# A change to a kernel

A Trainium2 kernel in raw Bass. Each change is traced through the code before it is run; then its result is given, and at the end why.

## The inputs

The reference program's inputs, by name, type and shape:

~~~text
x: float32 [2, 256, 128]
ctx_1024: float32 [2, 512, 128]
mask_BxS2_ff1: float32 [2, 512]
mask_SxS2_bk0: bool [256, 512]
mask_BxS2_ik1: int32 [2, 512]
L0_xattn_w_q: float32 [16, 128, 64]
L0_xattn_w_k: float32 [16, 128, 64]
L0_xattn_w_v: float32 [16, 128, 64]
L0_xattn_w_o: float32 [1024, 128]
L0_xattn_b_o: float32 [128]
L0_ffn_tile_sigs: float32 [8, 128]
L0_ffn_W: float32 [8, 128, 128]
L0_ffn_b: float32 [8, 128]
L1_xattn_Wq: float32 [128, 128]
L1_xattn_Wk: float32 [128, 128]
L1_xattn_Wv: float32 [128, 128]
L1_xattn_Wo: float32 [128, 128]
L1_ffn_Wq: float32 [128, 128]
L1_ffn_bq: float32 [128]
L1_ffn_Wk: float32 [128, 128]
L1_ffn_bk: float32 [128]
L1_ffn_Wv: float32 [128, 128]
L1_ffn_bv: float32 [128]
L1_ffn_Wo: float32 [128, 128]
L1_ffn_bo: float32 [128]
L1_ffn_ln1_g: float32 [128]
L1_ffn_ln1_b: float32 [128]
L1_ffn_ln2_g: float32 [128]
L1_ffn_ln2_b: float32 [128]
L1_ffn_gate_w: float32 [128, 8]
L1_ffn_gate_b: float32 [8]
L1_ffn_W1: float32 [8, 128, 512]
L1_ffn_b1: float32 [8, 512]
L1_ffn_W2: float32 [8, 512, 128]
L1_ffn_b2: float32 [8, 128]
L2_xattn_ln_gamma: float32 [128]
L2_xattn_ln_beta: float32 [128]
L2_xattn_w_q: float32 [128, 1024]
L2_xattn_w_kv: float32 [128, 2048]
L2_xattn_w_out: float32 [1024, 128]
L2_xattn_b_out: float32 [128]
L2_xattn_gate: float32 [1]
L2_ffn_weight: float32 [128, 128]
L2_ffn_bias: float32 [128]
L2_ffn_delta_w: float32 [128, 4]
L2_ffn_delta_act: float32 [1]
L3_xattn_Wq: float32 [128, 128]
L3_xattn_bq: float32 [128]
L3_xattn_Wk: float32 [128, 128]
L3_xattn_bk: float32 [128]
L3_xattn_Wv: float32 [128, 128]
L3_xattn_bv: float32 [128]
L3_ffn_attention_mask: float32 [4, 1, 512, 512]
L3_ffn_position_ids: int32 [4, 512]
L3_ffn_router_w: float32 [128, 1]
L3_ffn_router_b: float32 [1]
L3_ffn_wq: float32 [128, 128]
L3_ffn_wk: float32 [128, 128]
L3_ffn_wv: float32 [128, 128]
L3_ffn_wo: float32 [128, 128]
L3_ffn_w1: float32 [128, 512]
L3_ffn_w2: float32 [512, 128]
L3_ffn_ln1: float32 [128]
L3_ffn_ln2: float32 [128]
~~~

## The kernel

This version passes the check below. Parts that the changes do not touch are left out, as marked.

~~~python
from contextlib import ExitStack
import concourse.bass as bass
from concourse import mybir
F32 = mybir.dt.float32
F16 = mybir.dt.float16
BF16 = mybir.dt.bfloat16
I32 = mybir.dt.int32
U8 = mybir.dt.uint8
ALU = mybir.AluOpType
ACT = mybir.ActivationFunctionType
AX = mybir.AxisListType
P = 128
B, S, D = 2, 256, 128
SK = 512
# ... lines 15 to 21 left out
INNER = H * DH
NPAIR = INNER // P
E = 8
F = 512
NF = F // P
QB = 32
# ... lines 28 to 33 stand in the diff
GS = B * SLOTS
NXW = D + 1 + DN
PI = 3.141592653589793
LN2 = 0.6931471805599453
HPI = 2
UPH = B * 2
# ... lines 40 to 49 left out
L0X = Attention("L0x", H, SK, DH, project=True, mask="zero", scale=1.0 / DH)
L1X = Attention("L1x", H, SK, DN, mask="full")
L1F = Attention("L1f", H, S, DN)
L2X = Attention("L2x", H, SK, DH, project=True, scale=DH ** -0.5)
L3X = Attention("L3x", 1, SK, D, mask="row")
# ... lines 55 to 66 left out
NV = E * NF + len(COLS)
# ... lines 68 to 71 left out
def build(nc, A, out, upto=8):
    with ExitStack() as ctx:
        def sb(name, shape, dt=F32):
            return ctx.enter_context(nc.sbuf_tensor(name, shape, dt))
        named = {}
        def sem(name):
            if name not in named:
                named[name] = ctx.enter_context(nc.semaphore(name.replace(".", "_")))
            return named[name]
        bank = {b: ctx.enter_context(nc.psum_tensor(f"ps{b}", [P, 512], F32))
                for b in ["S0", "S1", "S2", "S3", "T0", "T1", "O", "M"]}
        full = {b: sem(f"full_{b}") for b in bank}
        free = {b: sem(f"free_{b}") for b in bank}
        fills = {b: 0 for b in bank}
        at = {}
        def take(pe, name, b, times=1):
# ... lines 88 to 91 left out
            return bank[b]
        def filled(eng, name, n=0):
            b, k = at[name]
            eng.wait_ge(full[b], k + 1 + n)
            return bank[b]
        def emptied(eng, name, n=0):
            b, k = at[name]
            eng.wait_ge(free[b], k + 1 + n)
        def full_of(name):
            return full[at[name][0]]
        def free_of(name):
            return free[at[name][0]]
# ... lines 104 to 107 left out
        cols = sb("cols", [P, NV])
        short = sb("short", [P, NSHORT])
        one = sb("one", [P, 1])
        minus_half = sb("minus_half", [P, NT])
        heads_of = sb("heads_of", [P, H])
        heads_one = sb("heads_one", [P, H])
        before = sb("before", [P, E, E])
# ... lines 115 to 117 left out
        Amat = sb("Amat", [P, H, D])
        V = sb("V", [P, NC, INNER])
        O = sb("Oall", [P, NT, INNER])
        row_b = V[:, 6, :]
        VNH = ctxTm[:].bitcast(F16)[:, 0:CTX].rearrange("p (k d) -> p k d", k=NC)
# ... lines 123 to 130 stand in the diff
        s3 = O[:, 3, 0:H * GS // 2].rearrange("p (k j) -> p k j", j=GS)
        p3 = Amat[:, 0:4, :].rearrange("p a c -> p (a c)").rearrange("p (k j) -> p k j", j=GS)
        p3T = Amat[0:GS, 8:16, :]
        Ast = [sb(f"Ast{k}", [P, D]) for k in range(2)]
        Qst = [sb(f"Qst{k}", [P, 2 * TOK], F16) for k in range(2)]
        Pb = [sb(f"Pb{k}", [P, SK]) for k in range(4)]
        PT = [sb(f"PT{k}", [P, SK]) for k in range(4)]
        PTH = [PT[k][:].bitcast(F16)[:, 0:SK] for k in range(4)]
        PTL = [PT[k][:].bitcast(F16)[:, SK:2 * SK] for k in range(4)]
        VH = V[:, 0:4, :].rearrange("p a c -> p (a c)").bitcast(F16).rearrange("p (k c) -> p k c", k=NC)
        VL = V[:, 4:8, :].rearrange("p a c -> p (a c)").bitcast(F16).rearrange("p (k c) -> p k c", k=NC)
# ... lines 142 to 147 stand in the diff
        mx = sb("mx", [P, 4])
        nm = sb("nm", [P, 4])
        Z = sb("Z", [P, 2 * UPH])
        rZ = sb("rZ", [P, 2, UPH])
        ln_st = sb("ln_st", [P, NT, 6])
        ln_mv = sb("ln_mv", [P, NT, 2])
        ln_ve = sb("ln_ve", [P, NT])
# ... lines 155 to 160 stand in the diff
        sq = sb("sq", [P, 13, D])
        sqT = sb("sqT", [P, 5, D])
        signs = sb("signs", [E, 2, D])
        signT = sb("signT", [P, E])
        route_b = sb("route_b", [E, D])
# ... lines 166 to 168 left out
        W1 = [sb(f"W1_{k}", [P, F]) for k in range(2)]
        W2 = [sb(f"W2_{k}", [P, NF, D]) for k in range(2)]
# ... lines 171 to 185 left out
        l3w2 = sb("l3w2", [P, NF, D])
# ... lines 187 to 201 left out
        par = sb("par", [P, 2])
# ... lines 203 to 282 left out
        def pe_wide_values(pe, L, parts, banks="S0 S1 S2 S3"):
            names = banks.split()
            pe.wait_ge(sem("ld.L0v"), 16) if L == "L0" else pe.wait_ge(sem("ld.L2"), 2 * 16)
# ... lines 286 to 291 left out
        def pe_attention(pe, a, KT, xT, last_v):
# ... lines 293 to 308 left out
            def proj(h, hh):
                pe.wait_ge(sem(f"{n}.ast"), h + 1)
                reuse(f"{n}.proj", h)
                pe.matmul(bank["M"][:], Ast[hh % 2][:], xT[:], start=True, stop=True).then_inc(full["M"], 1)
# ... lines 313 to 354 left out
            def rounds(i, first, last):
                for j in range(min(UPI, a.units)):
                    if not (last and j + AHEAD >= min(UPI, a.units)):
                        scores(*shift(i, j + AHEAD))
                    turn(i, j)
                    if not (first and j < 2):
                        values(*shift(i, j - 2))
                    if a.project and j % 4 == 1 and not last:
                        proj(i * HPI + j // 4 + 2, j // 4)
# ... lines 364 to 437 left out
            pe_tiles(pe, f"{name}.b", "O", lambda t: ohT[:, t * P:(t + 1) * P], lambda t: rows8[:], D)
        def pe_l1x_kv(pe):
            pe.wait_ge(sem("ld.L1x"), 4 * 16)
# ... lines 441 to 445 left out
            pe_context_kv(pe, "L1x", sqT[:, 1, :], sqT[:, 2, :])
        def pe_l0f(pe):
# ... lines 448 to 450 left out
            pe.wait_ge(sem("L0f.sign"), 1)
            ps = take(pe, "L0f.sigT", "O")
            pe.transpose(ps[:, 0:E], signs[:, 1, :], ident[0:E, 0:E]).then_inc(full["O"], 1)
            pe_ln(pe, "L0f", XN[1])
            emptied(pe, "L0f.sigT")
            emptied(pe, "L0f.xt")
            pe_tiles(pe, "L0f.sc", "M", lambda t: XT[1][:, t * P:(t + 1) * P], lambda t: signT[:], E)
            pe.wait_ge(sem("ld.L0f"), 3 * 16)
            for n in range(2 * NT):
                ps = take(pe, f"L0f.y{n}", f"S{n % 4}")
                half, t = n // NT, n % NT
                pe.matmul(ps[:], XT[1][:, t * P:(t + 1) * P],
                          route_w[:, 4 * half:4 * half + 4, :].rearrange("p e d -> p (e d)"),
                          start=True, stop=True).then_inc(full[f"S{n % 4}"], 1)
            pe_onehot_rows(pe, "L0f", route_b)
        def pe_l1x(pe):
            pe_ln(pe, "L1x", XN[0])
            emptied(pe, "L1x.xt")
            pe_one(pe, "L1x.q", "M", sqT[:, 0, :], XT[0][:])
            pe_attention(pe, L1X, KN, XT[0], ["L1x.v0", "L1x.v1"])
            pe_out(pe, L1X, lambda c: sqT[:, 3, :], 1)
            pe_wide_values(pe, "L2", range(0, 4))
# ... lines 473 to 481 left out
        def pe_l1f(pe):
            pe_ln(pe, "L1f", XN[1])
            emptied(pe, "L1f.xt")
            pe.wait_ge(sem("ld.L1f"), 4 * 16)
            pe_one(pe, "L1f.q", "M", sq[:, 4, :], XT[1][:])
            pe_one(pe, "L1f.k", "S0", sq[:, 5, :], XT[1][:])
            pe_tiles(pe, "L1f.v", "S1", lambda t: XT[1][:, t * P:(t + 1) * P], lambda t: sq[:, 6, :], D)
            pe_attention(pe, L1F, KN, XT[1], ["L1f.v"])
            pe_out(pe, L1F, lambda c: sq[:, 7, :], 1)
            pe_wide_prep(pe, "L2")
            pe_ln(pe, "L1g", XN[0])
            emptied(pe, "L1g.xt")
            pe.wait_ge(sem("ld.moe"), 2 * 16)
            pe_tiles(pe, "L1f.gate", "M", lambda t: XT[0][:, t * P:(t + 1) * P], lambda t: gate_w[:], E)
            pe_wide_values(pe, "L2", range(4, 6), "T0 T1")
            for k in range(NF):
                at[f"moe.h{k}"] = (f"S{k}", fills[f"S{k}"])
                fills[f"S{k}"] += E
            for k in range(2):
                at[f"moe.y{k}"] = (f"T{k}", fills[f"T{k}"])
# ... lines 502 to 522 stand in the diff
                    if not (last and k2 == 1):
                        hidden(i, k2 + 1)
                    outputs(i, k2)
# ... lines 526 to 531 stand in the diff
                rounds(i, False)
            rounds(E // 2 - 1, True)
        def pe_l2x(pe):
            pe_wide_values(pe, "L2", range(6, 2 * NC))
            pe_ln(pe, "L2x", XN[1])
            emptied(pe, "L2x.xt")
            pe_attention(pe, L2X, KW, XT[1], [f"L2.V{v}" for v in range(2 * NC)])
            pe.wait_ge(sem("ld.L2wo"), 16)
            pe_out(pe, L2X, lambda c: bigw[:, 3, c * P:(c + 1) * P], NPAIR)
        def pe_l2f(pe):
            pe.wait_ge(sem("ld.L3x"), 3 * 16)
            pe_context_kv(pe, "L3x", sq[:, 11, :], sq[:, 12, :])
# ... lines 544 to 548 left out
            emptied(pe, "L2f.xt")
            pe_tiles(pe, "L2f.y", "M", lambda t: XT[0][:, t * P:(t + 1) * P], lambda t: sqT[:, 4, :], D)
        def pe_l3x(pe):
            pe_ln(pe, "L3x", XN[1])
            emptied(pe, "L3x.xt")
            pe_one(pe, "L3x.q", "M", sq[:, 10, :], XT[1][:])
            pe_attention(pe, L3X, KN, XT[1], ["L3x.v0", "L3x.v1"])
        def pe_l3f(pe):
            def turned(name, src, b="O", parts=GS):
                ps = take(pe, name, b)
                pe.transpose(ps[:, 0:parts], src, ident[0:parts, 0:parts]).then_inc(full[b], 1)
            pe_ln(pe, "L3f", XN[0])
            emptied(pe, "L3f.xt")
            pe.wait_ge(sem("L3f.rw"), 1)
            pe_one(pe, "L3f.w", "M", rw_all[:], XT[0][:])
# ... lines 564 to 672 left out
        def act_copy(act, name, dst, n=512):
            ps = filled(act, name)
            nc.scalar.copy(dst, ps[:, 0:n]).then_inc(free_of(name), 1)
        def act_high(act, name, dst, bias=None, scale=1.0):
            ps = filled(act, name)
            src = ps[:] if len(dst.shape) == 2 else ps[:].rearrange("p (k d) -> p k d", d=dst.shape[-1])
# ... lines 679 to 684 left out
        def act_wide_prep(act, L):
# ... lines 686 to 688 left out
            for g in range(4):
                ps = filled(act, f"{L}.A{g}")
                nc.scalar.copy(Amat[:, heads(g), :], ps[:].rearrange("p (c d) -> p c d", c=4))\
                    .then_inc(free_of(f"{L}.A{g}"), 1)
# ... lines 693 to 695 left out
        def act_attention(act, a, last_mask=None):
            n = a.name
            def evac(i, j):
                ps = filled(act, f"{n}.T{j % 2}", affine(i, j, UPI, 2))
                if a.shared and j % 2:
                    if not isinstance(i, int) or i * UPI + j >= 4:
                        act.wait_ge(sem(f"{n}.split"), affine(i, j, UPI, 2) - 1)
                    nc.scalar.copy(P32[j // 2 % 2], ps[:]).then_inc(free[f"T{j % 2}"], 1)
                    return
                nc.scalar.copy(PTH[j % 4][:, 0:a.keys], ps[:, 0:a.keys]).then_inc(sem(f"{n}.high"), 1)
            def exps(i, j):
# ... lines 707 to 710 left out
                if not isinstance(i, int) or i * UPI + j >= 4:
                    b, base = at[f"{n}.T{j % 2}"]
                    act.wait_ge(full[b], base + affine(i, j - 4, UPI, 2) + 1)
                if j % UPH == 0 and (not isinstance(i, int) or i * HPI + j // UPH >= 2):
                    emptied(act, f"{n}.O", i * HPI + j // UPH - 2)
                src = Sm[j % 4] if a.mask else bank[f"S{j % 4}"]
                nc.scalar.activation(Pb[j % 4][:, 0:a.keys], src[:, 0:a.keys], ACT.Exp, bias=nm[:, j % 4:j % 4 + 1],
# ... lines 718 to 720 left out
            def proj(h, hh):
                filled(act, f"{n}.proj", h)
                if not isinstance(h, int) or h >= 2:
                    b, base = at[f"{n}.S3"]
                    act.wait_ge(full[b], base + h - 1)
                nc.scalar.mul(Qst[hh % 2][:, 0:TOK], bank["M"][:], a.scale).then_inc(sem(f"{n}.qhigh"), 1)
            def rounds(i, first, last):
                for j in range(min(UPI, a.units)):
                    if not (last and j + 1 >= min(UPI, a.units)):
                        exps(*shift(i, j + 1))
                    evac(i, j)
                    if a.project and j % 4 == 2 and not last:
                        proj(i * HPI + j // 4 + 2, j // 4)
# ... lines 734 to 737 left out
            run(act, a, rounds)
# ... lines 739 to 741 left out
        def act_context_kv(act, name, bias=None):
            for g in range(2):
                act_high(act, f"{name}.k{g}", KN[:, g * 512:(g + 1) * 512], bias)
            if name == "L1x":
                for g in range(2):
                    act_high(act, f"{name}.v{g}", VNH[:, 4 * g:4 * g + 4, :])
        def act_moe(act):
            act_wide_values(act, "L2", range(4, 6))
# ... lines 750 to 761 stand in the diff
                gelus(i, 0)
                gelus(i, 1)
        @block.scalar
        def _(act):
            act_copy(act, "ctxT0", ctxT[:, 0:512])
            act_copy(act, "L0x.xt", XT[0][:])
# ... lines 768 to 771 left out
            act_copy(act, "L1x.wT", sqT[:, 0:4, :].rearrange("p k d -> p (k d)"))
            act_context_kv(act, "L1x")
            if upto >= 2:
                act.wait_ge(sem("ld.L0f"), 3 * 16)
                nc.scalar.sign(signs[:, 1, :], signs[:, 0, :]).then_inc(sem("L0f.sign"), 1)
                act_copy(act, "L0f.xt", XT[1][:])
            if upto >= 3:
                act_copy(act, "L1x.xt", XT[0][:])
                act_high(act, "L1x.q", q16[:, 0:TOK], scale=float(DN) ** -0.5)
                act_attention(act, L1X)
                act_out(act, L1X, 1)
                act_wide_values(act, "L2", range(0, 4))
            if upto >= 4:
                act_copy(act, "L1f.xt", XT[1][:])
                act_high(act, "L1f.k", KN[:, 0:TOK], colp["L1_ffn_bk"])
                act_attention(act, L1F)
                act_out(act, L1F, 1)
                act_wide_prep(act, "L2")
                act_copy(act, "L1g.xt", XT[0][:])
                act_moe(act)
                act_wide_values(act, "L2", range(6, 2 * NC))
                act.wait_ge(sem("L3f.angle"), 1)
                nc.scalar.activation(xw[:, :, D + 1:NXW], ang[:], ACT.Sin).then_inc(sem("L3f.trig"), 1)
            if upto >= 5:
# ... lines 796 to 801 left out
                act_copy(act, "L2x.xt", XT[1][:])
                act_attention(act, L2X)
                act_out(act, L2X, NPAIR)
                act_context_kv(act, "L3x", colp["L3_xattn_bk"])
            if upto >= 6:
                act_copy(act, "L2f.xt", XT[0][:])
            if upto >= 7:
                act_copy(act, "L3x.xt", XT[1][:])
                act_attention(act, L3X)
            if upto >= 8:
                act_copy(act, "L3f.xt", XT[0][:])
# ... lines 813 to 816 left out
                nc.scalar.activation(h3[:].rearrange("p k s -> p (k s)"), ps[:, 0:NF * GS], ACT.Gelu_apprx_tanh)\
                    .then_inc(free_of("L3f.h"), 1)
        @block.vector
        def _(dve):
# ... lines 821 to 823 left out
                ins.then_inc(sem("dve_chain"), 1)
                dve.wait_ge(sem("dve_chain"), chain[0])
            def ln(name, src, dst, meanwhile=()):
                for t in range(NT):
                    ins = dve.bn_stats(ln_st[:, t, :], src[:, t, :])
                link(ins)
# ... lines 830 to 839 stand in the diff
            def copy(name, dst, n=512):
                ps = filled(dve, name)
                dve.tensor_copy(dst, ps[:, 0:n]).then_inc(free_of(name), 1)
            def low(name, dst, high, bias=None, scale=None):
                ps = filled(dve, name)
                dve.wait_ge(sem(f"high_{at[name][0]}"), highs[name])
                src = ps[:] if len(dst.shape) == 2 else ps[:].rearrange("p (k d) -> p k d", d=dst.shape[-1])
                if bias is not None:
                    ins = dve.scalar_tensor_tensor(out=dst, in0=src, scalar=bias, in1=high, op0=ALU.add,
                                                   op1=ALU.subtract)
                elif scale is not None:
                    ins = dve.scalar_tensor_tensor(out=dst, in0=src, scalar=scale, in1=high, op0=ALU.mult,
                                                   op1=ALU.subtract)
                else:
                    ins = dve.tensor_tensor(dst, src, high, ALU.subtract)
                ins.then_inc(free_of(name), 1)
            def halves(high, rest, src):
                link(dve.tensor_copy(high, src))
                return dve.tensor_tensor(rest, src, high, ALU.subtract)
# ... lines 859 to 874 left out
            def attention(a, bias=None):
                n = a.name
                reg = [0]
                def stat(i, j):
                    ps = filled(dve, f"{n}.S{j % 4}", affine(i, j, UPI, 4))
                    if a.mask and (not isinstance(i, int) or i * UPI + j >= 4):
# ... lines 881 to 890 left out
                    else:
                        add = bias(j)
                    dve.memset(small[:, 56 + j % 4:57 + j % 4], 0.0)
                    if a.mask == "full":
                        dve.tensor_tensor_reduce(Sm[j % 4][:, 0:a.keys], ps[:, 0:a.keys], add, -1.0, BIG, ALU.add,
# ... lines 896 to 909 left out
                def evac(i, j):
                    ps = bank[f"T{j % 2}"]
                    dve.wait_ge(sem(f"{n}.high"), (affine(i, j, UPI, 2) if a.shared else i * UPI + j) + 1)
                    dve.tensor_tensor(PTL[j % 4][:, 0:a.keys], ps[:, 0:a.keys], PTH[j % 4][:, 0:a.keys],
                                      ALU.subtract).then_inc(free[f"T{j % 2}"], 1)
# ... lines 915 to 937 left out
                def rounds(i, first, last):
                    for j in range(min(UPI, a.units)):
                        if a.project and j % 4 == 3 and not last:
                            proj(i * HPI + j // 4 + 2, j // 4)
                        end = min(UPI, a.units) if last else j + 4
                        if j + 2 < end:
                            stat(*shift(i, j + 2))
                        if a.mask == "zero":
                            if j + 3 < end:
                                zeros(*shift(i, j + 3))
                            if j + 2 < end:
                                negate(*shift(i, j + 2))
                        head = (i, j // 4 - 1) if j >= 4 else (i - 1, HPI - 1)
                        if j % 4 == 0 and not (first and j == 0):
                            recip(*head)
                        if j % 4 == 1 and not (first and j == 1):
                            norm(*head)
                        if not (a.shared and j % 2):
                            evac(i, j)
# ... lines 957 to 976 left out
            def add_out(name, bias=None):
# ... lines 978 to 980 left out
                dve.tensor_tensor(X[:], X[:], ps[:].rearrange("p (t d) -> p t d", t=NT), ALU.add)\
                    .then_inc(free_of(name), 1)
# ... lines 983 to 993 left out
            def l1x_low(g, k):
                if k == "k":
                    low(f"L1x.k{g}", KN[:, CTX + g * 512:CTX + (g + 1) * 512], KN[:, g * 512:(g + 1) * 512])
                else:
                    low(f"L1x.v{g}", VNL[:, 4 * g:4 * g + 4, :], VNH[:, 4 * g:4 * g + 4, :])
            def l0f():
                ln("L0f", X, XN[1], [lambda: l1x_low(0, "k"), lambda: l1x_low(1, "k")])
                for g in range(2):
                    l1x_low(g, "v")
                copy("vec", cols[:], NV)
                copy("L0f.sigT", signT[:], E)
                copy("L0f.sc", sc8[:].rearrange("p t e -> p (t e)"), NT * E)
                emptied(dve, "L0f.sc")
                choose(sc8, 1)
                dve.tensor_copy(small[:, 0:1], small[:, 62:63]).then_inc(sem("L0f.factors"), 1)
                done = [0] * NT
                for half in range(2):
                    for k in range(4):
                        for t in range(NT):
                            n = half * NT + t
                            if k == 0:
                                filled(dve, f"L0f.y{n}")
                                if half:
                                    emptied(dve, f"L0f.y{t}")
                            else:
                                dve.wait_ge(sem("dve_chain"), done[t])
                            ins = dve.scalar_tensor_tensor(out=X[:, t, :], in0=bank[f"S{t}"][:, k * P:(k + 1) * P],
# ... lines 1021 to 1026 left out
                            else:
                                ins.then_inc(free_of(f"L0f.y{n}"), 1)
                for t in range(NT):
                    emptied(dve, f"L0f.y{NT + t}")
                copy_rows("L0f.cT")
                ps = filled(dve, "L0f.b")
                dve.tensor_tensor(X[:], X[:], ps[:].rearrange("p (t d) -> p t d", t=NT), ALU.add)\
                    .then_inc(free_of("L0f.b"), 1)
                emptied(dve, "L0f.b")
            def copy_rows(name):
                ps = filled(dve, name)
                dve.tensor_copy(ohT[:], ps[0:E, :]).then_inc(free_of(name), 1)
            def l1x():
                ln("L1x", X, XN[0])
                low("L1x.q", q16[:, TOK:2 * TOK], q16[:, 0:TOK], scale=float(DN) ** -0.5)
                dve.tensor_copy(small[:, 0:1], small[:, 62:63]).then_inc(sem("L1x.keys"), 1)
                attention(L1X, lambda j: mask_n[:, j % 2, :])
                add_out("L1x.y")
            def scaled_add(dst, src, gamma, beta, more):
                link(dve.tensor_tensor(tmp[:], src[:], wide(rowp[gamma]), ALU.mult))
                link(dve.tensor_tensor(tmp[:], tmp[:], wide(rowp[beta]), ALU.add))
# ... lines 1048 to 1053 stand in the diff
                    step()
                emptied(dve, "vec")
                ps = filled(dve, "L1f.q")
                link(dve.tensor_scalar(Zt[:], ps[:], colp["L1_ffn_bq"], float(DN) ** -0.5, ALU.add, ALU.mult))
                halves(q16[:, 0:TOK], q16[:, TOK:2 * TOK], Zt[:]).then_inc(free_of("L1f.q"), 1)
                low("L1f.k", KN[:, CTX:CTX + TOK], KN[:, 0:TOK], bias=colp["L1_ffn_bk"])
                ps = filled(dve, "L1f.v")
                link(dve.tensor_tensor(tmp[:], ps[:].rearrange("p (t d) -> p t d", t=NT),
                                       wide(rowp["L1_ffn_bv"]), ALU.add))
                halves(VNH[:, 0:NT, :], VNL[:, 0:NT, :], tmp[:]).then_inc(free_of("L1f.v"), 1)
                dve.tensor_copy(small[:, 0:1], small[:, 62:63]).then_inc(sem("L1f.keys"), 1)
                attention(L1F)
                ps = filled(dve, "L1f.y")
                dve.tensor_tensor(y_sb[:], ps[:].rearrange("p (t d) -> p t d", t=NT), wide(rowp["L1_ffn_bo"]),
                                  ALU.add).then_inc(free_of("L1f.y"), 1)
                emptied(dve, "L1f.y")
# ... lines 1070 to 1075 stand in the diff
                dve.tensor_tensor(sc8[:], ps[:, 0:NT * E].rearrange("p (t e) -> p t e", e=E),
                                  shortp["L1_ffn_gate_b"].unsqueeze(1).broadcast_to([P, NT, E]), ALU.add)\
                    .then_inc(free_of("L1f.gate"), 1)
                emptied(dve, "L1f.gate")
                link(dve.tensor_reduce(rank[:], sc8[:], AX.X, ALU.max))
                dve.tensor_tensor(sc8[:], sc8[:], rank[:].unsqueeze(2).broadcast_to([P, NT, E]), ALU.subtract)\
                    .then_inc(sem("moe.centred"), 1)
                for step in lows("L2", range(4, 6)):
                    step()
                dve.wait_ge(sem("moe.exp"), 1)
                link(dve.tensor_reduce(rank[:], pr8[:], AX.X, ALU.add))
                link(dve.reciprocal(cnt[:], rank[:]))
                link(dve.tensor_tensor(pr8[:], pr8[:], cnt[:].unsqueeze(2).broadcast_to([P, NT, E]), ALU.mult))
                choose(pr8, 2)
                dve.tensor_tensor(oh8[:], oh8[:], pr8[:], ALU.mult).then_inc(sem("moe.factors"), 1)
                copy("L3f.pos", pos_p[:], NT)
                copy_rows("moe.cT")
                ps = filled(dve, "moe.b")
                dve.tensor_copy(acc[:], ps[:].rearrange("p (t d) -> p t d", t=NT)).then_inc(free_of("moe.b"), 1)
                emptied(dve, "moe.b")
                def add_up(i, k2):
# ... lines 1097 to 1103 stand in the diff
                                                       scalar=oh8[:, t, bass.ds(2 * i + k2, 1)], in1=acc[:, t, :],
# ... lines 1105 to 1115 stand in the diff
                link(scaled_add(acc, acc, "L1_ffn_ln2_g", "L1_ffn_ln2_b", XN[0]))
                link(dve.tensor_tensor(X[:], X[:], acc[:], ALU.add))
            def l2x():
                dve.wait_ge(sem("ld.L2f"), 2 * 16)
                dve.tensor_copy(dlt[:, 4:8], shortp["L2_ffn_delta_act"].broadcast_to([P, 4]))
                dve.tensor_copy(dlt[:, 0:4], dexp[:, 0:4]).then_inc(sem("L2f.delta"), 1)
                ln("L2a", X, y_sb, lows("L2", range(8, 10)))
                dve.wait_ge(sem("L2a.xn"), NT)
                ln("L2b", y_sb, y_sb, lows("L2", range(10, 12)))
                dve.wait_ge(sem("L2b.xn"), NT)
                scaled_add(XN[1], y_sb, "L2_xattn_ln_gamma", "L2_xattn_ln_beta", None).then_inc(sem("L2x.xn"), NT)
                halves(KW[:, 0:CTX], KW[:, CTX:2 * CTX], ctxT[:]).then_inc(sem("L2x.keys"), 1)
                for step in lows("L2", range(12, 16)):
# ... lines 1129 to 1140 left out
                for t in range(NT):
                    ps = filled(dve, f"L2x.y{t}")
                    dve.scalar_tensor_tensor(out=X[:, t, :], in0=ps[:, 0:P], scalar=tanh_g[:], in1=X[:, t, :],
                                             op0=ALU.mult, op1=ALU.add).then_inc(free_of(f"L2x.y{t}"), 1)
                for t in range(NT):
                    emptied(dve, f"L2x.y{t}")
            def l3x_k(g):
                low(f"L3x.k{g}", KN[:, CTX + g * 512:CTX + (g + 1) * 512], KN[:, g * 512:(g + 1) * 512],
                    bias=colp["L3_xattn_bk"])
            def l3x_v(g):
                ps = filled(dve, f"L3x.v{g}")
# ... lines 1152 to 1154 left out
                halves(VNH[:, 4 * g:4 * g + 4, :], VNL[:, 4 * g:4 * g + 4, :], part[:])\
                    .then_inc(free_of(f"L3x.v{g}"), 1)
            def quantise(dst, src, n, delta):
# ... lines 1158 to 1161 left out
                link(dve.tensor_reduce(am, src.rearrange("p (n k) -> p n k", k=QB), AX.X, ALU.max,
# ... lines 1163 to 1170 left out
                scb = sc.unsqueeze(2).broadcast_to([P, n, QB])
# ... lines 1172 to 1181 left out
            def l2f():
                copy("L2f.wT", sqT[:, 4, :], D)
                ln("L2fa", X, acc, [lambda: l3x_k(0), lambda: l3x_k(1)])
                dve.wait_ge(sem("L2fa.xn"), NT)
                quantise(y_sb[:].rearrange("p t d -> p (t d)"), acc[:].rearrange("p t d -> p (t d)"), NT * NQ,
                         dlt[:, 4:5].broadcast_to([P, NT * NQ])).then_inc(sem("L2f.xn"), NT)
# ... lines 1188 to 1190 left out
            def l3x():
# ... lines 1192 to 1194 left out
                halves(Qst[0][:, 0:TOK], Qst[0][:, TOK:2 * TOK], Zt[:]).then_inc(free_of("L3x.q"), 1)
                emptied(dve, "L3x.q")
                dve.tensor_copy(small[:, 0:1], small[:, 62:63]).then_inc(sem("L3x.qst"), 1)
                dve.tensor_copy(small[:, 1:2], small[:, 62:63]).then_inc(sem("L3x.keys"), 1)
# ... lines 1199 to 1221 left out
            def l3_positions():
                dve.wait_ge(sem("ld.pos"), 2 * 16)
                dve.tensor_copy(pos_f[:], pos_i[:]).then_inc(sem("L3f.posf"), 1)
                dve.tensor_copy(rw_all[:], colp["L3_ffn_router_w"].broadcast_to([P, P])).then_inc(sem("L3f.rw"), 1)
# ... lines 1226 to 1243 left out
            def l3f():
# ... lines 1245 to 1249 left out
                dve.tensor_scalar(wrow.rearrange("p t j -> p (t j)"), ps[:], shortp["L3_ffn_router_b"], None,
                                  ALU.add).then_inc(free_of("L3f.w"), 1)
# ... lines 1252 to 1275 left out
                dve.tensor_copy(xs[:], ps[0:GS, 0:NXW]).then_inc(free_of("L3f.xs"), 1)
# ... lines 1277 to 1279 left out
                dve.tensor_copy(G[:], ps[:, 0:NT * GS].rearrange("p (t s) -> p t s", t=NT).unsqueeze(2)
                                .broadcast_to([P, NT, 2, GS])).then_inc(free_of("L3f.g"), 1)
                ps = filled(dve, "L3f.hT")
                dve.tensor_copy(hnT[:], ps[:, 0:GS]).then_inc(free_of("L3f.hT"), 1)
# ... lines 1284 to 1288 left out
                dve.tensor_copy(qkv[:].rearrange("p k d -> p (k d)"), ps[0:GS, 0:3 * D]).then_inc(free_of("L3f.qkv"), 1)
# ... lines 1290 to 1301 left out
                dve.tensor_copy(pickT, ps[0:GS, :]).then_inc(free_of("L3f.pT"), 1)
                ps = filled(dve, "L3f.m")
                dve.tensor_tensor(sel_m[:], ps[:, 0:GS], block_m[:], ALU.add).then_inc(free_of("L3f.m"), 1)
                ps = filled(dve, "L3f.qkT")
                dve.tensor_copy(qkT[:].rearrange("p k s -> p (k s)"), ps[:, 0:2 * GS]).then_inc(free_of("L3f.qkT"), 1)
                emptied(dve, "L3f.qkT")
                dve.tensor_tensor(qm, qkT[:, 0, :].unsqueeze(1).broadcast_to([P, H, GS]),
                                  heads_of[:].unsqueeze(2).broadcast_to([P, H, GS]), ALU.mult).then_inc(sem("L3f.qm"), 1)
# ... lines 1310 to 1312 left out
                dve.tensor_tensor(s3, ps[:].rearrange("p (k j) -> p k j", j=GS), sel_m[:].unsqueeze(1).broadcast_to(pairs),
                                  ALU.add).then_inc(free_of("L3f.s"), 1)
# ... lines 1315 to 1323 left out
                for g in range(2):
                    ps = filled(dve, f"L3f.pt{g}")
                    dve.tensor_copy(p3T[:, 4 * g:4 * g + 4, :].rearrange("p k s -> p (k s)"), ps[0:GS, :])\
                        .then_inc(free_of(f"L3f.pt{g}"), 1)
                ps = filled(dve, "L3f.o")
                dve.wait_ge(sem("L3f.twice"), 1)
                link(dve.tensor_tensor(o3p[:].rearrange("p (h d) -> p h d", d=DN),
                                       ps[:, 0:D].rearrange("p (h d) -> p h d", d=DN),
                                       rz3[:].rearrange("p k r -> p (k r)").unsqueeze(2).broadcast_to([P, H, DN]),
                                       ALU.mult))
                dve.tensor_copy(small[:, 3:4], small[:, 62:63]).then_inc(free_of("L3f.o"), 1)
                dve.tensor_copy(small[:, 4:5], small[:, 62:63]).then_inc(sem("L3f.o3"), 1)
                ps = filled(dve, "L3f.oT")
                dve.tensor_copy(o3T[:], ps[:, 0:GS]).then_inc(free_of("L3f.oT"), 1)
                ps = filled(dve, "L3f.o2")
                dve.tensor_tensor(x1[:], ps[0:GS, 0:D], xs[:, 0:D], ALU.add).then_inc(free_of("L3f.o2"), 1)
# ... lines 1340 to 1342 left out
                dve.tensor_copy(hnT[:], ps[:, 0:GS]).then_inc(free_of("L3f.x1T"), 1)
                ps = filled(dve, "L3f.y")
                dve.tensor_tensor(x1[:], ps[0:GS, 0:D], x1[:], ALU.add).then_inc(free_of("L3f.y"), 1)
# ... lines 1346 to 1351 left out
            dve.memset(minus_half[:], -0.5).then_inc(sem("half"), 1)
            dve.wait_ge(sem("ld.x"), 16)
            ln("L0x", X, XN[0])
            copy("ctxT1", ctxT[:, 512:1024])
# ... lines 1356 to 1359 left out
            halves(KW[:, 0:CTX], KW[:, CTX:2 * CTX], ctxTm[:]).then_inc(sem("L0x.keys"), 1)
# ... lines 1361 to 1367 left out
            for t in range(NT):
                ps = filled(dve, f"L0x.y{t}")
                dve.tensor_tensor(X[:, t, :], X[:, t, :], ps[:, 0:P], ALU.add).then_inc(free_of(f"L0x.y{t}"), 1)
            for t in range(NT):
                emptied(dve, f"L0x.y{t}")
# ... lines 1373 to 1382 left out
            if upto >= 7:
                l3x()
            if upto >= 8:
                l3f()
            dve.tensor_copy(small[:, 61:62], small[:, 62:63]).then_inc(sem("done"), 1)
# ... lines 1388 to 1395 stand in the diff
                    emptied(pool, f"{L}.A{g}")
                for h in range(2):
                    pool.tensor_copy(Ast[h][:], Amat[:, h, :]).then_inc(sem(f"{n}.ast"), 1)
                def stage(i, k):
                    filled(pool, f"{n}.proj", i * HPI + k)
                    pool.tensor_copy(Ast[k][:], Amat[:, bass.ds(i * HPI + k + 2, 1), :].rearrange("p a d -> p (a d)"))\
                        .then_inc(sem(f"{n}.ast"), 1)
                def split(i, j):
                    u2 = affine(i, j, UPI, 2)
                    emptied(pool, f"{n}.T1", u2)
                    pool.tensor_tensor(PTH[j % 4], P32[j // 2 % 2], one[:].broadcast_to([P, SK]), ALU.mult)\
                        .then_inc(sem(f"{n}.shigh"), 1)
                    pool.wait_ge(sem(f"{n}.shigh"), u2 + 1)
                    pool.tensor_tensor(PTL[j % 4], P32[j // 2 % 2], PTH[j % 4], ALU.subtract)\
                        .then_inc(sem(f"{n}.split"), 1)
                def rounds(i, first, last):
                    for j in range(1, UPI, 2):
                        if j % 4 == 1 and not last:
                            stage(i, j // 4)
                        if a.shared:
                            split(i, j)
                run(pool, a, rounds)
            def stage_heads(a, q):
# ... lines 1419 to 1421 left out
                def stage(h, k):
                    pool.tensor_tensor(Qst[k][:], q16, heads_one[:, bass.ds(h, 1)].broadcast_to([P, 2 * TOK]), ALU.mult)\
# ... lines 1424 to 1426 left out
                with pool.Fori(1, a.heads // 2) as i:
# ... lines 1428 to 1435 left out
            rstd("L0x")
# ... lines 1437 to 1455 left out
            pool.memset(one[:], 1.0).then_inc(sem("consts"), 1)
# ... lines 1457 to 1460 left out
            if upto >= 2:
                rstd("L0f")
            if upto >= 3:
                rstd("L1x")
                stage_heads(L1X, "L1x.q")
            if upto >= 4:
# ... lines 1467 to 1472 stand in the diff
                rstd("L2b")
                stage_A(L2X, "L2")
            if upto >= 6:
                rstd("L2fa")
            if upto >= 7:
                rstd("L3x")
            if upto >= 8:
                rstd("L3f")
                for k in range(2):
                    pool.wait_ge(sem("L3f.ms"), k + 1)
                    pool.tensor_tensor(ss[:, 2:3], ss[:, 1:2], s_half[:], ALU.pow).then_inc(sem("L3f.rms"), 1)
        @block.sync
        def _(sp):
# ... lines 1486 to 1488 left out
            for k, w in enumerate(("q", "k", "v")):
# ... lines 1490 to 1497 left out
            for name, n in ROWS:
                src = A[name] if n == 1 else A[name].rearrange("e d -> (e d)")
                sp.dma_start(rows[:, ROW_AT[name]:ROW_AT[name] + n, :].rearrange("p e d -> p (e d)"),
                             src.partition_broadcast(P)).then_inc(sem("ld.rows"), 16)
            sp.dma_start(vec[0:E * NF, :], A["L1_ffn_b1"].rearrange("e (k p) -> (e k) p", p=P)).then_inc(sem("ld.vec"), 16)
            for k, name in enumerate(COLS):
                src = A[name] if len(A[name].shape) == 1 else A[name].rearrange("d o -> (d o)")
                sp.dma_start(vec[E * NF + k:E * NF + k + 1, :], src.unsqueeze(0)).then_inc(sem("ld.vec"), 16)
# ... lines 1506 to 1509 left out
            sp.dma_start(signs[:, 0, :], A["L0_ffn_tile_sigs"]).then_inc(sem("ld.L0f"), 16)
            sp.dma_start(route_b[:], A["L0_ffn_b"]).then_inc(sem("ld.L0f"), 16)
            for k, w in enumerate(("Wq", "Wk", "Wv", "Wo")):
                sp.dma_start(sq[:, k, :], A[f"L1_xattn_{w}"]).then_inc(sem("ld.L1x"), 16)
                sp.dma_start(sq[:, 4 + k, :], A[f"L1_ffn_{w}"]).then_inc(sem("ld.L1f"), 16)
            sp.dma_start(mask_i[:], A["mask_BxS2_ik1"].rearrange("b s -> (b s)").partition_broadcast(P))\
                .then_inc(sem("ld.mask_i"), 16)
            sp.dma_start(gate_w[:], A["L1_ffn_gate_w"]).then_inc(sem("ld.moe"), 16)
            sp.dma_start(b2w[:], A["L1_ffn_b2"]).then_inc(sem("ld.moe"), 16)
            sp.dma_start(sq[:, 8, :], A["L2_ffn_weight"]).then_inc(sem("ld.L2f"), 16)
            sp.dma_start(dexp[:, 0:4], A["L2_ffn_delta_w"]).then_inc(sem("ld.L2f"), 16)
            for k, w in enumerate(("Wq", "Wk", "Wv")):
                sp.dma_start(sq[:, 10 + k, :], A[f"L3_xattn_{w}"]).then_inc(sem("ld.L3x"), 16)
# ... lines 1523 to 1528 left out
            for k, w in enumerate(("wq", "wk", "wv")):
# ... lines 1530 to 1533 left out
            if upto >= 4:
                def expert_W1(e, k2):
                    sp.dma_start(W1[k2][:], A["L1_ffn_W1"][bass.ds(e, 1), :, :].rearrange("a d f -> d (a f)"))\
                        .then_inc(sem(f"ld.W1_{k2}"), 16)
                def expert_W2(e, k2):
                    sp.dma_start(W2[k2][:], A["L1_ffn_W2"][bass.ds(e, 1), :, :].rearrange("a (k p) d -> p (a k) d", p=P))\
                        .then_inc(sem(f"ld.W2_{k2}"), 16)
                for k2 in range(2):
                    expert_W1(k2, k2)
                    expert_W2(k2, k2)
            if upto >= 5:
# ... lines 1545 to 1547 left out
                sp.dma_start(bigw[:, 0, :], A["L2_xattn_w_q"]).then_inc(sem("ld.L2"), 16)
                sp.dma_start(bigw[:, 1:3, :].rearrange("p k c -> p (k c)"), A["L2_xattn_w_kv"]).then_inc(sem("ld.L2"), 16)
                sp.wait_ge(sem("L0x.ast"), H)
                sp.dma_start(route_w, A["L0_ffn_W"].rearrange("e d o -> d e o")).then_inc(sem("ld.L0f"), 16)
                filled(sp, "L0x.y3")
                sp.dma_start(bigw[:, 3, :].rearrange("p (c d) -> p c d", c=NPAIR),
                             A["L2_xattn_w_out"].rearrange("(c p) d -> p c d", p=P)).then_inc(sem("ld.L2wo"), 16)
            if upto >= 4:
# ... lines 1556 to 1564 stand in the diff
                    if k_.startswith("ld."):
                        tot = {"ld.rows": 16 * len(ROWS), "ld.vec": 16 * (1 + len(COLS)), "ld.short": 16 * len(SHORT), "ld.L0": 48, "ld.L2": 32,
                               "ld.L0f": 48, "ld.L1x": 64, "ld.L1f": 64, "ld.moe": 32, "ld.L2f": 32, "ld.L3x": 48,
                               "ld.amask": 32, "ld.pos": 32, "ld.L3f": 96}.get(k_, 64 if k_[3] == "W" else 16)
                        sp.wait_ge(named[k_], tot)
            sp.wait_ge(sem("done"), 1)
# ... lines 1571 to 1596 left out
~~~

## The check

Each version is built for the chip and then run in the instruction-level simulator with its race detector on. The run must end, and the outputs must be finite and agree with the reference within bounds. A version can fail by a data race, a semaphore race, a deadlock, NaN or inf, wrong values, a read of memory that it has not written, or a refusal by the build. The simulator fills memory that was never written with NaN and refuses most reads of bytes that still belong to an earlier tile. The race detector takes semaphore waits and drains, with what follows from them, as order. Queue order serves between TensorE's matmuls and transposes, except in the row-tile case below; on another engine it does not order a compute instruction's write after an earlier compute instruction's read, whatever the distance. It also counts as data races, when nothing orders them, two engines on one PSUM bank and 32-partition quadrant, reads included; two matmuls from different row tiles of one tiling mode into one bank and quadrant; and two Pool instructions in which different Q7 cores both read or both write the same 16 partitions, the cores being counted from each operand's start partition. A wait on an engine's compute instruction covers its earlier compute instructions. Most reads of SBUF or PSUM bytes last written under another tensor's name are refused, padding included.

## Change 1, to the kernel above

~~~diff
--- before.py
+++ after.py
@@ -28,6 +28,7 @@
 NQ = D // QB
 EPS = 1e-5
 BIG = 3.0e38
+LAYER_NORMS = ["L0x", "L0f", "L1x", "L1f", "L1fn", "L1gn", "L2a", "L2b", "L2fa", "L3x", "L3f"]
 PARTS = ((0, 0), (1, 0), (0, 1))
 SLOTS = 32
 NSEL = int(0.125 * S) - 1
@@ -123,8 +124,6 @@
         VNL = ctxTm[:].bitcast(F16)[:, CTX:2 * CTX].rearrange("p (k d) -> p k d", k=NC)
         ctx_in = V[:, NC - 1, :].rearrange("p (c d) -> p c d", c=NC)
         OT = V[:, 0:4, :].rearrange("p a c -> p (a c)").rearrange("p (c t) -> p c t", c=NPAIR)
-        HT = [O[:, 2 * k:2 * k + 2, :].rearrange("p a c -> p (a c)").rearrange("p (k t) -> p k t", k=NF)
-              for k in range(2)]
         cmp1 = O[:, 0, :].rearrange("p (t j) -> p t j", t=NT)
         cmp2 = O[:, 1, :].rearrange("p (t j) -> p t j", t=NT)
         qm = O[:, 2, :].rearrange("p (h k) -> p h k", h=H)
@@ -142,6 +141,10 @@
         scores_m = sb("scores_m", [P, 4, SK])
         Sm = [scores_m[:, k, :] for k in range(4)]
         Zt = sb("Zt", [P, SK])
+        HT16 = [O[:, 2 * k:2 * k + 2, :].rearrange("p a c -> p (a c)").bitcast(F16)
+                .rearrange("p (h k t) -> p h k t", h=2, k=NF) for k in range(2)]
+        W1h = [Sm[k].bitcast(F16).rearrange("p (h f) -> p h f", h=2) for k in range(2)]
+        W2h = [Sm[2 + k].bitcast(F16).rearrange("p (h f) -> p h f", h=2) for k in range(2)]
         wqT = scores_m[:, 0:2, :].rearrange("p a (c d) -> p (a c) d", d=D)
         wkT = scores_m[:, 2:4, :].rearrange("p a (c d) -> p (a c) d", d=D)
         q_x, q_b = Sm[0], Sm[1]
@@ -155,6 +158,7 @@
         ln_rs = sb("ln_rs", [P, NT])
         XN = [sb(f"XN{k}", [P, NT, D]) for k in range(2)]
         XT = [sb(f"XT{k}", [P, TOK]) for k in range(2)]
+        X16 = XT[1][:].bitcast(F16).rearrange("p (h t) -> p h t", h=2)
         tmp = sb("tmp", [P, NT, D])
         y_sb = sb("y_sb", [P, NT, D])
         acc = sb("acc", [P, NT, D])
@@ -502,21 +506,25 @@
                 fills[f"T{k}"] += E // 2
             def hidden(i, k2):
                 par = k2 % 2
-                pe.wait_ge(sem(f"ld.W1_{par}"), 16 * (i + k2 // 2 + 1))
+                pe.wait_ge(sem("moe.w1"), 2 * i + k2 + 1)
                 for k in range(NF):
                     b, base = at[f"moe.h{k}"]
                     pe.wait_ge(free[b], base + 2 * i + k2)
-                    pe.matmul(bank[b][:], W1[par][:, k * P:(k + 1) * P], XT[0][:], start=True, stop=True)\
-                        .then_inc(full[b], 1)
+                    for m, (wpart, xpart) in enumerate(PARTS):
+                        mm = pe.matmul(bank[b][:], W1h[par][:, wpart, k * P:(k + 1) * P], X16[:, xpart, :],
+                                       start=(m == 0), stop=(m == 2))
+                    mm.then_inc(full[b], 1)
             def outputs(i, k2):
                 b, base = at[f"moe.y{k2}"]
-                pe.wait_ge(sem(f"ld.W2_{k2}"), 16 * (i + 1))
+                pe.wait_ge(sem("moe.w2"), 2 * i + k2 + 1)
                 pe.wait_ge(free[b], base + i)
-                emptied(pe, f"moe.h{NF - 1}", 2 * i + k2)
+                pe.wait_ge(sem("moe.hlow"), NF * (2 * i + k2 + 1))
                 for t in range(NT):
                     for k in range(NF):
-                        mm = pe.matmul(bank[b][:, t * P:(t + 1) * P], HT[k2][:, k, t * P:(t + 1) * P],
-                                       W2[k2][:, k, :], start=(k == 0), stop=(k == NF - 1))
+                        for m, (hpart, wpart) in enumerate(PARTS):
+                            mm = pe.matmul(bank[b][:, t * P:(t + 1) * P], HT16[k2][:, hpart, k, t * P:(t + 1) * P],
+                                           W2h[k2][:, wpart, k * D:(k + 1) * D],
+                                           start=(k == 0 and m == 0), stop=(k == NF - 1 and m == 2))
                 mm.then_inc(full[b], 1)
             def rounds(i, last):
                 for k2 in range(2):
@@ -526,6 +534,7 @@
             pe.wait_ge(sem("L3f.posf"), 1)
             ps = take(pe, "L3f.pos", "O")
             pe.transpose(ps[:, 0:NT], pos_f[:], ident[0:NT, 0:NT]).then_inc(full["O"], 1)
+            pe.wait_ge(sem("moe.x"), 1)
             hidden(0, 0)
             pe_onehot_rows(pe, "moe", b2w)
             with pe.Fori(0, E // 2 - 1) as i:
@@ -750,12 +759,19 @@
             act.wait_ge(sem("moe.centred"), 1)
             nc.scalar.activation(pr8[:], sc8[:], ACT.Exp).then_inc(sem("moe.exp"), 1)
             def gelus(i, k2):
-                for k in range(NF):
-                    ps = filled(act, f"moe.h{k}", 2 * i + k2)
-                    if k == 0 and not (isinstance(i, int) and i == 0):
-                        filled(act, f"moe.y{k2}", i - 1)
-                    nc.scalar.activation(HT[k2][:, k, :], ps[:], ACT.Gelu,
-                                         bias=cols[:, bass.ds((2 * i + k2) * NF + k, 1)]).then_inc(free_of(f"moe.h{k}"), 1)
+                e = 2 * i + k2
+                for k in range(NF + 1):
+                    if k < NF:
+                        ps = filled(act, f"moe.h{k}", e)
+                        if not isinstance(e, int) or e >= 1:
+                            act.wait_ge(sem("moe.hlow"), NF * (e - 1) + k + 1)
+                        nc.scalar.activation(Pb[k][:], ps[:], ACT.Gelu, bias=cols[:, bass.ds(e * NF + k, 1)])\
+                            .then_inc(free_of(f"moe.h{k}"), 1)
+                    if k:
+                        if k == 1 and not (isinstance(i, int) and i == 0):
+                            filled(act, f"moe.y{k2}", i - 1)
+                        emptied(act, f"moe.h{k - 1}", e)
+                        nc.scalar.copy(HT16[k2][:, 0, k - 1, :], Pb[k - 1][:]).then_inc(sem("moe.hhigh"), 1)
             gelus(0, 0)
             gelus(0, 1)
             with act.Fori(1, E // 2) as i:
@@ -830,10 +846,10 @@
                 for t in range(NT):
                     ins = dve.bn_aggr(ln_mv[:, t, :], ln_st[:, t, :])
                 link(ins)
-                dve.tensor_scalar(ln_ve[:], ln_mv[:, :, 1], EPS, None, ALU.add).then_inc(sem(f"{name}.var"), 1)
+                dve.tensor_scalar(ln_ve[:], ln_mv[:, :, 1], EPS, None, ALU.add).then_inc(sem("ln.var"), 1)
                 for step in meanwhile:
                     step()
-                dve.wait_ge(sem(f"{name}.rstd"), 1)
+                dve.wait_ge(sem("ln.rstd"), LAYER_NORMS.index(name) + 1)
                 for t in range(NT):
                     dve.tensor_scalar(dst[:, t, :], src[:, t, :], ln_mv[:, t, 0:1], ln_rs[:, t:t + 1],
                                       ALU.subtract, ALU.mult).then_inc(sem(f"{name}.xn"), 1)
@@ -1048,6 +1064,12 @@
                 if more is None:
                     return dve.tensor_copy(dst[:], tmp[:])
                 return dve.tensor_tensor(dst[:], tmp[:], more[:], ALU.add)
+            def split_W1(i, k2):
+                dve.wait_ge(sem(f"ld.W1_{k2}"), 16 * (i + 1))
+                dve.tensor_copy(W1h[k2][:, 0, :], W1[k2][:]).then_inc(sem("moe.w1high"), 1)
+                dve.wait_ge(sem("moe.w1high"), 2 * i + k2 + 1)
+                dve.tensor_tensor(W1h[k2][:, 1, :], W1[k2][:], W1h[k2][:, 0, :], ALU.subtract)\
+                    .then_inc(sem("moe.w1"), 1)
             def l1f():
                 ln("L1f", X, XN[1], lows("L2", range(0, 2)))
                 for step in lows("L2", range(2, 4)):
@@ -1070,6 +1092,11 @@
                 ln("L1fn", y_sb, y_sb)
                 dve.wait_ge(sem("L1fn.xn"), NT)
                 scaled_add(XN[0], y_sb, "L1_ffn_ln1_g", "L1_ffn_ln1_b", XN[1]).then_inc(sem("L1g.xn"), NT)
+                emptied(dve, "L1g.xt")
+                halves(X16[:, 0, :], X16[:, 1, :], XT[0][:]).then_inc(sem("moe.x"), 1)
+                filled(dve, "L2.A3")
+                split_W1(0, 0)
+                split_W1(0, 1)
                 l3_positions()
                 ps = filled(dve, "L1f.gate")
                 dve.wait_ge(sem("ld.short"), 16 * len(SHORT))
@@ -1097,7 +1124,7 @@
                     ps = filled(dve, f"moe.y{k2}", i)
                     if k2:
                         emptied(dve, "moe.y0", i)
-                    elif not isinstance(i, int):
+                    elif not (isinstance(i, int) and i == 0):
                         emptied(dve, "moe.y1", i - 1)
                     for t in range(NT):
                         ins = dve.scalar_tensor_tensor(out=acc[:, t, :], in0=ps[:, t * P:(t + 1) * P],
@@ -1105,11 +1132,24 @@
                                                        op0=ALU.mult, op1=ALU.add)
                     ins.then_inc(free_of(f"moe.y{k2}"), 1)
                 l3_angles()
-                add_up(0, 0)
-                add_up(0, 1)
-                with dve.Fori(1, E // 2) as i:
-                    add_up(i, 0)
-                    add_up(i, 1)
+                def rounds(i, first, last):
+                    for k2 in range(2):
+                        e = 2 * i + k2
+                        for k in range(NF):
+                            dve.wait_ge(sem("moe.hhigh"), NF * e + k + 1)
+                            dve.tensor_tensor(HT16[k2][:, 1, k, :], Pb[k][:], HT16[k2][:, 0, k, :], ALU.subtract)\
+                                .then_inc(sem("moe.hlow"), 1)
+                        if not last:
+                            split_W1(i + 1, k2)
+                        if k2:
+                            add_up(i, 0)
+                        elif not first:
+                            add_up(i - 1, 1)
+                rounds(0, True, False)
+                with dve.Fori(1, E // 2 - 1) as i:
+                    rounds(i, False, False)
+                rounds(E // 2 - 1, False, True)
+                add_up(E // 2 - 1, 1)
                 emptied(dve, "moe.y1", E // 2 - 1)
                 ln("L1gn", acc, acc, lows("L2", range(6, 8)))
                 dve.wait_ge(sem("L1gn.xn"), NT)
@@ -1388,8 +1428,8 @@
         @block.gpsimd
         def _(pool):
             def rstd(name):
-                pool.wait_ge(sem(f"{name}.var"), 1)
-                pool.tensor_tensor(ln_rs[:], ln_ve[:], minus_half[:], ALU.pow).then_inc(sem(f"{name}.rstd"), 1)
+                pool.wait_ge(sem("ln.var"), LAYER_NORMS.index(name) + 1)
+                pool.tensor_tensor(ln_rs[:], ln_ve[:], minus_half[:], ALU.pow).then_inc(sem("ln.rstd"), 1)
             def stage_A(a, L):
                 n = a.name
                 for g in range(4):
@@ -1467,6 +1507,22 @@
                 rstd("L1f")
                 stage_heads(L1F, "L1f.q")
                 rstd("L1fn")
+                filled(pool, "L2.A3")
+                def split_W2(i, k2, first):
+                    pool.wait_ge(sem(f"ld.W2_{k2}"), 16 * (i + 1))
+                    if not first:
+                        filled(pool, f"moe.y{k2}", i - 1)
+                    src = W2[k2][:].rearrange("p k d -> p (k d)")
+                    pool.tensor_tensor(W2h[k2][:, 0, :], src, one[:].broadcast_to([P, NF * D]), ALU.mult)\
+                        .then_inc(sem("moe.w2high"), 1)
+                    pool.wait_ge(sem("moe.w2high"), 2 * i + k2 + 1)
+                    pool.tensor_tensor(W2h[k2][:, 1, :], src, W2h[k2][:, 0, :], ALU.subtract)\
+                        .then_inc(sem("moe.w2"), 1)
+                for k2 in range(2):
+                    split_W2(0, k2, True)
+                with pool.Fori(1, E // 2) as i:
+                    for k2 in range(2):
+                        split_W2(i, k2, False)
                 rstd("L1gn")
             if upto >= 5:
                 rstd("L2a")
@@ -1556,9 +1612,9 @@
                 with sp.Fori(1, E // 2) as i:
                     for k2 in range(2):
                         e = 2 * i + k2
-                        filled(sp, f"moe.h{NF - 1}", e - 2)
+                        sp.wait_ge(sem("moe.w1"), e - 1)
                         expert_W1(e, k2)
-                        filled(sp, f"moe.y{k2}", i - 1)
+                        sp.wait_ge(sem("moe.w2"), e - 1)
                         expert_W2(e, k2)
             if upto < 8:
                 for k_ in list(named):
~~~

### Trace

1. Hunks in order.
- `LAYER_NORMS`: eleven names.
- `HT` removed. `HT16` is a F16 view of O (high and low). `W1h` lies over Sm[0..1] and `W2h` over Sm[2..3], all in `scores_m`. `X16` lies over XT[1].
- PE `hidden`/`outputs`: three products per block; new waits `moe.w1`, `moe.w2`, `moe.hlow`, `moe.x`; banks S0-3 and T0-1.
- ACT `gelus`: Gelu into Pb[k], then a copy to the high half; `moe.hhigh`.
- DVE `ln`, Pool `rstd`: shared `ln.var`, `ln.rstd`.
- DVE: `split_W1`, the X16 halves, `rounds` with the lows, `add_up` one step late.
- Pool: `split_W2`. SP: waits on `moe.w1` and `moe.w2`.

2. Shapes. GS = 64, and `p3` gives 512/64 = 8 rows. `heads(g)` covers 4 heads for g in 0..3, so H = 16. TOK = 512 and NT = NF = 4, with INNER = 1024. O[:, 2k:2k+2, :] is 2048 fp32 = 4096 F16 = 2·4·512, as `HT16` asks. Sm[k] is 512 fp32 = 1024 F16 = 2·512. XT[1] is the same. `W2h[..][:, wpart, k*D:(k+1)*D]` matches the `p (k d)` flattening of W2. The views stay inside their own tensors, so no name changes. SBUF does not grow.

3. Shared layer-norm semaphores. Could a count be met by the wrong norm? DVE order: L0x, L0f, L1x, L1f, L1fn, L1gn, L2a, L2b, L2fa, L3x, L3f. The Pool `rstd` calls run in that order too, with L1gn after the W2 loop. Each later `ln.var` increment follows a DVE wait for `ln.rstd` of the norm before, so increments cannot pile up. ln_ve is not rewritten before Pool has read it, by the same wait. L1fn is index 4: both sides wait for 5.

4. XT[1] reuse. Who still reads the fp32 XT[1]? PE reads it for L1f.q, k and v, and perhaps in the attention; all precede the L1g transposes in the PE stream. DVE does `emptied(dve, "L1g.xt")`, which follows an ACT copy, which waited for those transposes. So the earlier PE reads are covered, and XT[0] is complete for `halves`. The link inside `halves` orders high before low, and `moe.x` is on the low. PE waits for it before `hidden(0, 0)`. The next writer is ACT at L2x.xt, whose full wait comes after every expert matmul. The order stands.

5. Sm reuse. wqT and wkT feed the four L2.A fills. DVE `filled(dve, "L2.A3")` and Pool `filled(pool, "L2.A3")` wait for the last. L1F has no mask, so its exponentials read the bank and not Sm. The later users seen, q_x/q_b in l2f and the row mask of L3X, come after the loop. Whether `l3_positions`, `l3_angles` or `lows` use Sm or Pb is in left-out lines.

6. W1 path. `split_W1(0,0)` waits for ld.W1_0 ≥ 16; w1high ≥ 1; w1 = 1. `split_W1(0,1)` gives w1 = 2. PE `hidden(0,0)` waits for 1, `hidden(0,1)` for 2, `hidden(0,2)` for 3 with par 0. DVE round 0, k2 = 0, rewrites W1h[0] after hhigh ≥ 4. Has PE finished expert 0's hidden matmuls? ACT's fourth high copy follows its Gelu, which waited for full S3 of expert 0; the earlier matmuls are in PE order. DVE's own earlier read of the high half is ordered through w1, PE, ACT and hhigh, so queue order is not relied on. Middle trip i = 1: split_W1(2, k2) waits for 48, and w1high reaches 5 and 6. Last: i = 2 splits experts 6 and 7, w1 = 8; `rounds(3, …, True)` splits none. SP loads e after w1 ≥ e−1: for e = 2 that is 1, expert 0's low half done, whose source read is the last of W1[0]. No early overwrite.

7. W2 path. Pool splits 0 and 1 give w2 = 2. At i = 1, k2 = 0 it waits for ld.W2_0 ≥ 32 and `filled(pool, "moe.y0", 0)`, so PE has read W2h[0] for expert 0. PE itself waited for w2 ≥ 1, which orders Pool's earlier read of its high half. Low waits for w2high ≥ 3. SP for e = 2 waits for w2 ≥ 1; at e = 7 for 6. All Pool operands start at partition 0, so each core keeps its own 16 partitions. Both inputs are SBUF. The multiply by `one` is the form of the shared split.

8. Pb and HT16. ACT at e = 0 writes Pb[k] after full S{k} of expert 0, after all L1F transposes. At e = 1, k = 0 it waits for hlow ≥ 1; at e = 5, k = 2 for 4·4+3 = 19, which is expert 4's third low. That low waited for ACT's copy through hhigh, so both readers of Pb[k] are covered. The copy waits for free S{k−1} ≥ base+1+e, ACT's own Gelu. High goes into HT16[k2] only after `filled(moe.y{k2}, i-1)` at k = 1; the later copies are behind that wait. The DVE low follows hhigh and so inherits it. PE `outputs` needs hlow = 4(e+1): 4 for expert 0, 32 for expert 7. Waiting for the low covers the high by the hhigh chain.

9. Can the longer ring stall? PE: hidden 0, moe rows, hidden 1 (free S by Gelu 0), outputs 0 (hlow 4). ACT Gelu 1 needs hlow 1, from DVE round 0, which needs PE's moe.cT, moe.b and `l3_angles` first. PE gives cT and b before it needs hlow. DVE: lows 0, split 2 (SP needs w1 ≥ 1), lows 1, split 3, add_up(0,0). PE has hidden 1 and then outputs 0, so y0 arrives. Round 1: lows 2 need hidden 2 (w1 ≥ 3, met), then split 4. SP reaches W1(4) after W2(3), needing w2 ≥ 2. Then add_up(0,1): outputs 1 needs hlow 8, met. Split 5 needs W1(5), queued behind W2(4), which needs w2 ≥ 3: Pool's split 2 needs y0 of expert 0, met, and its load. add_up(1,0): outputs 2 needs free T0 ≥ base+1, given by add_up(0,0). Last round: lows 6, add_up(2,1), lows 7, add_up(3,0), then add_up(3,1). hidden 7 precedes outputs 6; nothing waits backwards. Before the loop, DVE gives `moe.x` and posf without waiting for PE's later work.

10. Is the accumulator ordered? add_up(0,1) waits `emptied(moe.y0, 0)`. add_up(1,0), with i symbolic, waits for y1 of 0. With i = 3 as an int the changed condition still waits for y1 of 2; the old `not isinstance` test would have missed it. The index 2(i−1)+1 runs over 1, 3 in the loop and 5 in the last round.

11. PSUM. One start per group, at m = 0 (and k = 0); stop at m = 2. The four t groups of a T bank follow one another on disjoint columns; the PSUM page says a start clears bits and not data, so finished groups survive. DVE lows read Pb, not the S banks, so S{k} is shared only by PE and ACT under full/free. T is PE and DVE. F16 operands are on both sides of each matmul, fp32 out.

12. Values. With two halves of F16, the three products leave out only the low×low product. Normalised x, weights and Gelu outputs lie in F16 range. The gate still reads the fp32 XT[0].

13. Weighing. No fault found. The riskiest access is DVE's rewrite of W1h[k2] in `rounds` while PE may still stream it, closed by `dve.wait_ge(sem("moe.hhigh"), NF * e + k + 1)`. The remaining doubt is scratch used in unseen helpers. The forecast is a pass.

Verdict before the run: it passes the check (chance of passing: 85 in 100).

### Result

The version passed the check.

## Why change 1 passed

A near version failed with a data race:

~~~text
RaceCondition: Single-core race (core 0)
READ(acc) without proper synchronization with prior op WRITE(acc) which is DVE instruction #1145, but this READ is only synchronized with DVE instructions through #1144.
Prior Instruction I-6703 : DVE TensorScalarPtr wait:S[free_T0]>=108 out=[dt.float32@acc_set:[[512, 128], [1, 128]]] in=[dt.float32@psT1_set:[[512, 128], [1, 128]], dt.float32@oh8_set+5:[[32, 128], [1, 1]], dt.float32@acc_set:[[512, 128], [1, 128]]] op0=AluOpType.mult reverse0=False op1=AluOpType.add reverse1=False apply_transpose=False is_tensor_scalar_addr=False is_scalar_tensor_tensor=True is_tensor_tensor_scan=False negate_second_output=False 
[cut]
~~~

From that version to this one:

~~~diff
--- before.py
+++ after.py
@@ -1125,5 +1125,5 @@
                     if k2:
                         emptied(dve, "moe.y0", i)
-                    elif not isinstance(i, int):
+                    elif not (isinstance(i, int) and i == 0):
                         emptied(dve, "moe.y1", i - 1)
                     for t in range(NT):
~~~

The easiest place to break is the seam where `rounds(E // 2 - 1, False, True)` leaves the loop. There `add_up(2, 1)` is followed by the lows of expert 7 and then by `add_up(3, 0)`, with the plain integer 3. Both calls read and write `acc`. This version tests `elif not (isinstance(i, int) and i == 0)`, so `emptied(dve, "moe.y1", i - 1)` waits for the last instruction of `add_up(2, 1)`.

The near version tested only `not isinstance(i, int)`, so the integer 3 skipped that wait. Its message names a write of `acc` that reads `psT1` and `oh8_set+5`. Since 2·2+1 = 5, that is `add_up(2, 1)` at t = 0. The reading instruction is cut; likely it is `add_up(3, 0)` at t = 0. The `moe.hhigh` waits in between do not help: ACT's chain reaches back only to the `moe.hlow` increments of expert 6, issued before `add_up(2, 1)`.

In the passing kernel before the change, the only integer was 0 and the loop ran to `E // 2`, so every later `k2 = 0` call had the wait.

The deciding rule is that a DVE read of bytes an earlier DVE instruction wrote needs a wait or an explicit drain. The Trainium skill's VectorE page agrees: the DRAIN after every DVE op does not make this safe. The chip was not run.

The trace in hindsight. The forecast was right. Step 10 decided it: it tried i = 3 as an integer, found the wait for y1 of 2, and said the old test would have missed it, which the near run bears out. Its factor indices 1, 3 and 5 recount correctly, the last being the message's `oh8_set+5`. Step 13 ranked the `W1h` rewrite as riskiest, and its wait does close it. Step 5 left open whether `l3_positions`, `l3_angles` or `lows` use Sm or Pb, in left-out lines; the pass settles that for this check. Step 12's F16 range was a guess, settled only for the test's inputs.

To carry over. When the last trip of a hardware loop is peeled off and called with a plain integer, recheck every `isinstance(i, int)` guard on a wait, since a test that stood for "first trip" now also skips the wait on the last.
